# A change to a kernel

A Trainium2 kernel in Tile. Each change is traced through the code before it is run; then its result is given, and at the end why.

## The inputs

The reference program's inputs, by name, type and shape:

~~~text
x: float32 [4, 1024, 512]
ctx_1024: float32 [4, 1024, 512]
L0_xattn_Wq: float32 [512, 512]
L0_xattn_Wk: float32 [512, 512]
L0_xattn_Wv: float32 [512, 512]
L0_xattn_bv: float32 [512]
L0_xattn_Wo: float32 [512, 512]
L0_xattn_bo: float32 [512]
L0_ffn_controller: float32 [512, 32, 4]
L0_ffn_f1: float32 [512, 32, 4, 32]
L0_ffn_bias: float32 [32, 4, 32]
L0_ffn_f2: float32 [32, 4, 32, 512]
~~~

## The kernel

This version passes the check below.

~~~python
import math
from collections import deque
from contextlib import ExitStack
import concourse.bass as bass
import concourse.tile as tile
from concourse import mybir
from concourse.bass import ds, ts
from concourse.masks import make_identity
from concourse._compat import with_exitstack
F32 = mybir.dt.float32
BF16 = mybir.dt.bfloat16
AF = mybir.ActivationFunctionType
ALU = mybir.AluOpType
AX = mybir.AxisListType
PSUM = bass.MemoryType.PSUM
P = 128
EPS = 1e-5
NEG = -3.0e38
def layernorm_stats(nc, pool, x, n, eps_exp):
    stats = pool.tile([P, n, 6], F32, tag="ln_stats", name="ln_stats")
    mv = pool.tile([P, n, 2], F32, tag="ln_mv", name="ln_mv")
    rstd = pool.tile([P, n], F32, tag="ln_rstd", name="ln_rstd")
    for i in range(n):
        nc.vector.bn_stats(stats[:, i, :], x[:, i, :])
        nc.vector.bn_aggr(mv[:, i, :], stats[:, i, :])
    nc.vector.tensor_scalar_add(rstd, mv[:, :, 1], EPS)
    nc.gpsimd.tensor_tensor(rstd, rstd, eps_exp[:, :n], ALU.pow)
    return mv, rstd
@with_exitstack
def attention_phase(
    ctx: ExitStack, tc, consts, x, ctxT, wqT, wkT, wvT, bv, woT, bo, ctrl, tie, x2_dram, routed
):
    nc = tc.nc
    ident, ident16, mhalf = consts
    B, D, S = ctxT.shape
    HD = 32
    NC = D // P
    NT = S // P
    R = P // HD
    HS = 512
    scale = 1.0 / math.sqrt(HD)
    NU = B * NC
    LARGE, SMALL, TURN = 0.86, 0.11, 0.2
    now, dve, act, bank = [0.0], [0.0], [0.0], [0.0]
    read = deque([0.0] * 3)
    def given(engine, cost):
        engine[0] = max(engine[0], now[0] + 0.2) + cost
        return engine[0]
    def scores_free():
        return max(read[0], read[1]) + 0.1
    def scores_given(work, engine, cost):
        now[0] = max(now[0], scores_free()) + work
        for _ in range(2):
            read.popleft()
            read.append(given(engine, cost))
    opool = ctx.enter_context(tc.tile_pool(name="attn_out", bufs=1))
    units = ExitStack()
    wpool = units.enter_context(tc.tile_pool(name="attn_w", bufs=1))
    cpool = units.enter_context(tc.tile_pool(name="attn_ctx", bufs=3))
    kvpool = units.enter_context(tc.tile_pool(name="attn_kv", bufs=3))
    qpool = units.enter_context(tc.tile_pool(name="attn_q", bufs=2))
    ppool = units.enter_context(tc.tile_pool(name="attn_p", bufs=6))
    apool = units.enter_context(tc.tile_pool(name="attn_acc", bufs=4))
    spool = units.enter_context(tc.tile_pool(name="attn_small", bufs=2))
    ps_s = units.enter_context(tc.tile_pool(name="ps_s", bufs=3, space=PSUM))
    ps_av = units.enter_context(tc.tile_pool(name="ps_av", bufs=1, space=PSUM))
    ps_m = units.enter_context(tc.tile_pool(name="ps_m", bufs=1, space=PSUM))
    weights = {}
    def load_weight(key, src):
        w = (opool if key == "o" else wpool).tile([P, NC, D], F32, tag=f"w_{key}", name=f"w_{key}")
        nc.sync.dma_start(w, src.rearrange("(c p) n -> p c n", p=P))
        weights[key] = w
    cts, xnTs = {}, {}
    def load_ctx(b, half):
        ct = cpool.tile([P, NC, HS], F32, tag="ct", name=f"ct_{b}_{half}")
        nc.sync.dma_start(ct, ctxT[b, :, ts(half, HS)].rearrange("(c p) t -> p c t", p=P))
        cts[b, half] = ct
    def load_step(b, half):
        load_ctx(b, half)
        return
        yield
    aside = deque()
    x_t = x.rearrange("b (h t p) d -> b h p t d", p=P, t=4)
    def ln_steps(b):
        held, ready, stats = {}, {}, {}
        def load(half):
            if half == 0:
                xnTs[b] = qpool.tile([P, NC, S], F32, tag="xnT", name=f"xnT_{b}", bufs=1)
            xt = qpool.tile([P, 4, D], F32, tag="xt", name=f"xt_{b}_{half}", bufs=1)
            nc.sync.dma_start(xt, x_t[b, half])
            held[half] = xt
        def measure(half, i):
            if i == 0:
                stats[half] = (
                    spool.tile([P, 6], F32, tag="ln_stats", name=f"ln_stats_{b}_{half}"),
                    spool.tile([P, 4, 2], F32, tag="ln_mv", name=f"ln_mv_{b}_{half}"),
                    spool.tile([P, 4], F32, tag="ln_rstd", name=f"ln_rstd_{b}_{half}"),
                )
            st, mv, rstd = stats[half]
            nc.vector.bn_stats(st, held[half][:, i, :])
            nc.vector.bn_aggr(mv[:, i, :], st)
            given(dve, 1.0)
            if i == 3:
                nc.vector.tensor_scalar_add(rstd, mv[:, :, 1], EPS)
                nc.gpsimd.tensor_tensor(rstd, rstd, mhalf, ALU.pow)
        def center(t):
            half, i = divmod(t, 4)
            st, mv, rstd = stats[half]
            xn = qpool.tile([P, D], F32, tag="xn", name=f"xn_{b}_{t}")
            nc.vector.tensor_scalar(
                xn, held[half][:, i, :], mv[:, i, 0:1], rstd[:, i : i + 1],
                ALU.subtract, ALU.mult,
            )
            given(dve, 0.6)
            ready[t] = xn
        def prepare(half):
            for i in range(4):
                aside.append(lambda i=i: measure(half, i))
            aside.append(lambda: None)
            aside.append(lambda: center(4 * half))
        def step(t):
            while t not in ready:
                aside.popleft()()
            if t % 4 < 3:
                center(t + 1)
            xn = ready.pop(t)
            px = single([P, NC, P], f"px_{b}_{t}")
            for c in range(NC):
                nc.tensor.transpose(px[:, c, :], xn[:, ts(c, P)], ident)
            yield 4 * SMALL, act, 0.6
            nc.scalar.copy(xnTs[b][:, :, ts(t, P)], px)
        return load, prepare, step
    ks, vs, qs = {}, {}, {}
    first = [True]
    def single(shape, name):
        if first[0]:
            return ps_s.tile(shape, F32, tag="sc", name=name)
        return ps_m.tile(shape, F32, tag="pm", name=name)
    def kq_steps(u):
        b, hc = divmod(u, NC)
        def k_step(half):
            if half == 0:
                ks[u] = kvpool.tile([P, S], F32, tag="kT", name=f"kT_{u}")
            pk = single([P, HS], f"pk_{u}_{half}")
            for c in range(NC):
                nc.tensor.matmul(
                    pk, lhsT=weights["k"][:, c, ts(hc, P)], rhs=cts[b, half][:, c, :],
                    start=(c == 0), stop=(c == NC - 1),
                )
                yield (LARGE,) if c < NC - 1 else (LARGE, act, 0.6)
            nc.scalar.copy(ks[u][:, ts(half, HS)], pk)
        def q_step(half):
            if half == 0:
                qs[u] = kvpool.tile([P, S], F32, tag="qT", name=f"qT_{u}")
            pq = single([P, HS], f"pq_{u}_{half}")
            for c in range(NC):
                nc.tensor.matmul(
                    pq, lhsT=weights["q"][:, c, ts(hc, P)], rhs=xnTs[b][:, c, ts(half, HS)],
                    start=(c == 0), stop=(c == NC - 1),
                )
                yield (LARGE,) if c < NC - 1 else (LARGE, act, 0.6)
            nc.scalar.activation(qs[u][:, ts(half, HS)], pq, AF.Copy, scale=scale)
        return [q_step(0), q_step(1)], [k_step(0), k_step(1)]
    def v_steps(u):
        b, hc = divmod(u, NC)
        def v_step(half):
            if half == 0:
                vs[u] = kvpool.tile([P, NT, P], F32, tag="v", name=f"v_{u}", bufs=2)
            pv = single([P, 4, P], f"pv_{u}_{half}")
            for t in range(4):
                for c in range(NC):
                    nc.tensor.matmul(
                        pv[:, t, :], lhsT=cts[b, half][:, c, ts(t, P)],
                        rhs=weights["v"][:, c, ts(hc, P)],
                        start=(c == 0), stop=(c == NC - 1),
                    )
                yield (LARGE,) if t < 3 else (LARGE, dve, 0.7)
            nc.vector.tensor_tensor(
                vs[u][:, ts(half, 4), :], pv,
                bv_sb[:, ts(hc, P)].unsqueeze(1).to_broadcast([P, 4, P]), ALU.add,
            )
        return [v_step(0), v_step(1)]
    atTs = {}
    residuals = {}
    def load_residual(b, t):
        xt = opool.tile([P, D], F32, tag="xr", name=f"xr_{b}_{t}", bufs=3)
        nc.sync.dma_start(xt, x[b, ts(t, P), :])
        nc.gpsimd.tensor_tensor(xt, xt, bo_sb, ALU.add)
        residuals[b, t] = xt
    moments = opool.tile([P, B * NT, 2], F32, tag="moments", name="moments")
    def measure_row(b, t, x2):
        st = opool.tile([P, 6], F32, tag="row_stats", name=f"row_stats_{b}_{t}", bufs=2)
        nc.vector.bn_stats(st, x2)
        nc.vector.bn_aggr(moments[:, b * NT + t, :], st)
        given(dve, 1.0)
    def o_step(b, t, ahead=None):
        if (b, t) not in residuals:
            load_residual(b, t)
        if ahead:
            load_residual(*ahead)
        po = ps_m.tile([P, D], F32, tag="pm", name=f"po_{b}_{t}")
        for c in range(NC):
            nc.tensor.matmul(
                po, lhsT=atTs[b * NC + c][:, ts(t, P)], rhs=weights["o"][:, c, :],
                start=(c == 0), stop=(c == NC - 1),
            )
            yield (LARGE,) if c < NC - 1 else (LARGE, dve, 0.7)
        xt = residuals.pop((b, t))
        nc.vector.tensor_tensor(xt, po, xt, ALU.add)
        nc.sync.dma_start(x2_dram[ds(b * S + t * P, P), :], xt)
        aside.append(lambda: measure_row(b, t, xt))
    masks = []
    for name, base in (("first", 0), ("strict", -1)):
        m = wpool.tile([P, P], BF16, tag=f"mask_{name}", name=f"mask_{name}")
        nc.gpsimd.memset(m, 0.0)
        nc.gpsimd.affine_select(
            out=m, in_=m, compare_op=ALU.is_ge, fill=NEG, base=base,
            pattern=[[-(P + 2), P]], channel_multiplier=P + 1,
        )
        masks.append(m)
    ones16 = wpool.tile([P, P], BF16, tag="ones16", name="ones16")
    nc.gpsimd.memset(ones16, 1.0)
    pick = wpool.tile([P, 4, HD], F32, tag="pick", name="pick")
    spread = wpool.tile([P, 4, P], F32, tag="spread", name="spread")
    nc.gpsimd.memset(pick, 0.0)
    for g in range(4):
        for m in range(g, HD, 4):
            nc.gpsimd.memset(pick[:, g, m : m + 1], 1.0)
        nc.vector.tensor_copy(
            spread[:, g, :].rearrange("p (r m) -> p r m", m=HD),
            ident.rearrange("p (r m) -> p r m", m=HD)[:, :, g : g + 1].to_broadcast([P, R, HD]),
        )
    mxs_tiles = []
    for n in range(2):
        m = wpool.tile([P, 4, R, HD], BF16, tag=f"mxs{n}", name=f"mxs{n}")
        nc.vector.memset(m, 0.0)
        mxs_tiles.append(m)
    nms, mxTs = {}, {}
    pieces = [(i, c0, min(HS, (i + 1) * P - c0)) for i in range(NT) for c0 in range(0, (i + 1) * P, HS)]
    def score_piece(u, k):
        i, c0, n = pieces[k]
        kT, qT = ks[u], qs[u]
        half = i // 4
        if (u, half) not in nms:
            nms[u, half] = spool.tile([P, 2, 4, R], F32, tag=f"nm{half}", name=f"nm_{u}_{half}")
        nm = nms[u, half]
        scs = [
            ps_s.tile([P, 2, HS], F32, tag="sc", name=f"sc_{u}_{k}_{g}") for g in range(2)
        ]
        diag = c0 + n == (i + 1) * P
        for r in range(R):
            rr = ds(r * HD, HD)
            nc.tensor.matmul(
                scs[r // 2][:, r % 2, :n], lhsT=qT[rr, ts(i, P)], rhs=kT[rr, ds(c0, n)],
                start=True, stop=not diag,
            )
        if diag:
            for r in range(R):
                nc.tensor.matmul(
                    scs[r // 2][:, r % 2, ds(n - P, P)], lhsT=ident16,
                    rhs=masks[0 if i == 0 else 1], start=False, stop=True,
                )
        scores_given(LARGE * n / HS + (0.45 if diag else 0.1), dve, 0.15 + 2.1e-3 * n)
        for g in range(2):
            nc.vector.tensor_reduce(
                nm[:, c0 // HS, i % 4, ts(g, 2)], scs[g][:, :, :n], AX.X, ALU.max, negate=True
            )
    def split_maxima(u, half):
        nm = nms.pop((u, half))
        if half == 1:
            nc.vector.tensor_tensor(nm[:, 0], nm[:, 0], nm[:, 1], ALU.min)
        mxs = mxs_tiles[half]
        n = nm[:, 0]
        nc.vector.tensor_copy(mxs[:, :, :, 0], n)
        rest = spool.tile([P, 4, R], F32, tag="rest", name=f"rest_{u}_{half}")
        nc.vector.tensor_tensor(rest, n, mxs[:, :, :, 0], ALU.subtract)
        nc.vector.tensor_copy(mxs[:, :, :, 1], rest)
        nc.vector.tensor_tensor(rest, rest, mxs[:, :, :, 1], ALU.subtract)
        nc.vector.tensor_copy(mxs[:, :, :, 2], rest)
        given(dve, 1.0)
        yield None
        pt = ps_m.tile([P, 4, P], BF16, tag="pm", name=f"pmx_{u}_{half}")
        for i in range(4):
            nc.tensor.transpose(pt[:, i, :], mxs[:, i].rearrange("p r m -> p (r m)"), ident16)
        yield 0.3, dve, 0.4
        mxT = spool.tile([P, HS], BF16, tag=f"mxT{half}", name=f"mxT_{u}_{half}", bufs=1 + half)
        nc.vector.tensor_copy(mxT, pt.rearrange("p i q -> p (i q)"))
        mxTs[u, half] = mxT
    blocks = [(h, j) for h in range(2) for j in range(4 * (h + 1))]
    prs, accs, avs = {}, {}, {}
    def first_query(h, j):
        return max(0, j - 4 * h) * P
    def key_block(u, k):
        h, j = blocks[k]
        kT, qT, mxT = ks[u], qs[u], mxTs[u, h]
        q0 = first_query(h, j)
        n = HS - q0
        scs = [
            ps_s.tile([P, 2, HS], F32, tag="sc", name=f"st_{u}_{k}_{g}") for g in range(2)
        ]
        for r in range(R):
            rr = ds(r * HD, HD)
            nc.tensor.matmul(
                scs[r // 2][:, r % 2, :n], lhsT=kT[rr, ts(j, P)],
                rhs=qT[rr, ds(h * HS + q0, n)], start=True, stop=False,
            )
        for r in range(R):
            rr = ds(r * HD, HD)
            nc.tensor.matmul(
                scs[r // 2][:, r % 2, :n], lhsT=ones16[rr, :], rhs=mxT[rr, ds(q0, n)],
                start=False, stop=True,
            )
        scores_given(1.07 * n / HS + 0.22, act, 0.2 + 1.8e-3 * n)
        prs[u, k] = []
        for g in range(2):
            pr = ppool.tile([P, 2, HS], F32, tag="pr", name=f"pr_{u}_{k}_{g}")
            nc.scalar.activation(pr[:, :, :n], scs[g][:, :, :n], AF.Exp)
            if j >= 4 * h:
                d = pr[:, :, :P]
                nc.gpsimd.affine_select(
                    out=d, in_=d, compare_op=ALU.is_ge, fill=0.0, base=0 if j == 0 else -1,
                    pattern=[[0, 2], [P + 1, P]], channel_multiplier=-(P + 2),
                )
            prs[u, k].append(pr)
    def add_sums(u, k, g, engine):
        h, j = blocks[k]
        q0 = first_query(h, j)
        n = HS - q0
        pr = prs[u, k][g]
        if j == 1:
            acc = apool.tile([P, 2, HS], F32, tag="acc", name=f"acc_{u}_{h}_{g}")
            accs[u, h, g] = acc
            before = prs[u, k - 1][g]
            if q0:
                engine.tensor_copy(acc[:, :, :q0], before[:, :, :q0])
            engine.tensor_tensor(acc[:, :, q0:], before[:, :, q0:], pr[:, :, :n], ALU.add)
        elif j > 1:
            acc = accs[u, h, g][:, :, q0:]
            engine.tensor_tensor(acc, acc, pr[:, :, :n], ALU.add)
        if engine is nc.vector and j:
            given(dve, 0.1 + 2.2e-3 * n)
    def weigh_values(u, k):
        h, j = blocks[k]
        q0 = first_query(h, j)
        last = 4 * (h + 1) - 1
        if j == 0:
            avs[u, h] = ps_av.tile([P, HS], F32, tag="av", name=f"av_{u}_{h}")
        pr = prs[u, k]
        for r in range(R):
            rr = ds(r * HD, HD)
            nc.tensor.matmul(
                avs[u, h][rr, q0:], lhsT=vs[u][:, j, rr], rhs=pr[r // 2][:, r % 2, : HS - q0],
                start=(j == 0), stop=(j == last),
            )
        now[0] += LARGE * (HS - q0) / HS + 0.14
        if j == last:
            given(act, 0.6)
            raw = qpool.tile([P, HS], F32, tag="raw", name=f"raw_{u}_{h}", bufs=1)
            nc.scalar.copy(raw, avs.pop((u, h)))
            avs[u, h] = raw
        if k:
            prs.pop((u, k - 1), None)
    def normalize(u, h):
        pd = ps_m.tile([P, P], F32, tag="pm", name=f"pd_{u}_{h}")
        for g in range(4):
            for r in range(R):
                nc.tensor.matmul(
                    pd[ds(r * HD, HD), :], lhsT=pick[:, g, :],
                    rhs=accs[u, h, r // 2][:, r % 2, ts(g, P)],
                    start=(g == 0), stop=(g == 3),
                )
        yield 0.9, dve, 1.0
        rd = spool.tile([P, P], F32, tag="rd", name=f"rd_{u}_{h}")
        nc.vector.reciprocal(rd, pd)
        yield None
        pb = ps_m.tile([P, 4, P], F32, tag="pm", name=f"pb_{u}_{h}")
        for g in range(4):
            nc.tensor.matmul(pb[:, g, :], lhsT=spread[:, g, :], rhs=rd, start=True, stop=True)
        yield 4 * 2 * SMALL, dve, 0.7
        if h == 0:
            atTs[u] = opool.tile([P, S], F32, tag="atT", name=f"atT_{u}", bufs=7)
        nc.vector.tensor_tensor(
            atTs[u][:, ts(h, HS)], avs.pop((u, h)), pb.rearrange("p g q -> p (g q)"), ALU.mult
        )
    fill, soon, done = deque(), deque(), set()
    open_step, owed = [None], [0.0]
    def run(step):
        for part in step:
            if part:
                now[0] += part[0]
    def advance(step):
        part = next(step, None)
        if part is None:
            return False
        now[0] += part[0]
        owed[0] -= part[0]
        if len(part) == 1:
            return True
        bank[0] = given(part[1], part[2])
        more = next(step, "end")
        if more is None:
            soon.append((now[0] + 1.5, step))
        return False
    def choose(force):
        for i in range(len(soon)):
            if soon[i][0] <= now[0] or (force and not fill):
                step = soon[i][1]
                del soon[i]
                return step
        return fill.popleft()[1] if fill else None
    def slot(credit, until=0.0):
        owed[0] += credit
        if owed[0] > 0 or now[0] < until:
            now[0] += TURN
        while owed[0] > 0 or now[0] < until:
            if open_step[0] is None:
                if now[0] < bank[0]:
                    return
                open_step[0] = choose(False)
                if open_step[0] is None:
                    return
            if not advance(open_step[0]):
                open_step[0] = None
    def one_part():
        if open_step[0] is None:
            open_step[0] = choose(True)
        if not advance(open_step[0]):
            open_step[0] = None
    def named(steps, costs, *names):
        def noted(step, name):
            yield from step
            done.add(name)
        for step, cost, name in zip(steps, costs, names):
            fill.append((cost, noted(step, name)))
    def ensure(*names):
        while not done.issuperset(names):
            one_part()
    def begin(step, wait):
        next(step)
        soon.append((now[0] + wait, step))
    ln_load, ln_prepare, ln_step = ln_steps(0)
    load_ctx(0, 0)
    load_weight("k", wkT)
    ln_load(0)
    load_weight("v", wvT)
    bv_sb = wpool.tile([P, D], F32, tag="bv", name="bv_sb")
    nc.sync.dma_start(bv_sb, bv.partition_broadcast(P))
    load_weight("q", wqT)
    load_ctx(0, 1)
    q_first, k_first = kq_steps(0)
    v_first = v_steps(0)
    for half in range(2):
        ln_prepare(half)
        while aside:
            aside.popleft()()
        run(k_first[half])
        run(v_first[half])
        for t in range(4 * half, 4 * half + 4):
            run(ln_step(t))
        if half == 0:
            ln_load(1)
            load_weight("o", woT)
            bo_sb = opool.tile([P, D], F32, tag="bo", name="bo_sb")
            nc.sync.dma_start(bo_sb, bo.partition_broadcast(P))
        run(q_first[half])
    first[0] = False
    def o_todo(b, t0, t1):
        return [o_step(b, t, ahead=(b, t + 1) if t + 1 < NT else None) for t in range(t0, t1)]
    def add(kind, u, steps, cost=4 * LARGE, first=0):
        named(steps, [cost] * len(steps), *((kind, u, first + n) for n in range(len(steps))))
    STEPS = len(blocks)
    LAG = 2
    pending, sums = deque(), deque()
    next_ln = None
    for half in range(2):
        done.update((kind, 0, half) for kind in "qkv")
    for u in range(-1, NU):
        b, hc = divmod(u, NC)
        q_todo, k_todo = kq_steps(u + 2) if u + 2 < NU else ([], [])
        v_todo = v_steps(u + 1) if 0 < u + 1 < NU else []
        more = 0 <= b < B - 1
        rows, r0 = [], 0
        if b > 0:
            if hc == 0:
                load_residual(b - 1, 0)
            ends = (3, 6, 8, 8) if more else (2, 4, 8, 8)
            r0 = ends[hc - 1] if hc else 0
            rows = o_todo(b - 1, r0, ends[hc])
        if more and hc == 1:
            next_ln = ln_steps(b + 1)
            next_ln[0](0)
            aside.append(lambda: None)
            next_ln[1](0)
            load_ctx(b + 1, 0)
            add("q", u + 2, q_todo)
            add("v", u + 1, v_todo)
            add("k", u + 2, k_todo)
            add("o", b - 1, rows, first=r0)
            add("x", b + 1, [next_ln[2](t) for t in range(4)], 4 * SMALL)
        elif more and hc == 2:
            ensure(("x", b + 1, 3))
            next_ln[0](1)
            aside.append(lambda: None)
            next_ln[1](1)
            add("q", u + 2, q_todo[:1])
            add("v", u + 1, v_todo)
            add("c", b + 1, [load_step(b + 1, 1)], 0.0)
            add("k", u + 2, k_todo[:1])
            add("o", b - 1, rows, first=r0)
            add("x", b + 1, [next_ln[2](t) for t in range(4, NT)], 4 * SMALL, first=4)
            add("k", u + 2, k_todo[1:], first=1)
            add("q", u + 2, q_todo[1:], first=1)
        else:
            add("q", u + 2, q_todo)
            add("v", u + 1, v_todo)
            add("k", u + 2, k_todo)
            add("o", b - 1, rows, first=r0)
        total = sum(cost for cost, _ in fill) + 4.0
        owed[0] = 0.0
        for k in range(STEPS):
            if u + 1 < NU:
                if k in (0, 4):
                    ensure(("q", u + 1, k // 4), ("k", u + 1, k // 4))
                score_piece(u + 1, k)
                if k == 4:
                    begin(split_maxima(u + 1, 0), 3.0)
                if k == STEPS - 1:
                    begin(split_maxima(u + 1, 1), 3.0)
            weighed = False
            slot(total / (2 * STEPS), scores_free() if u >= 0 else 0.0)
            if u >= 0 and len(pending) == LAG and now[0] < scores_free():
                pending.popleft()()
                weighed = True
            if u >= 0:
                h, j = blocks[k]
                while (u, h) not in mxTs:
                    one_part()
                key_block(u, k)
            if sums:
                sums.popleft()()
            if aside:
                aside.popleft()()
            if len(pending) == LAG and not weighed:
                pending.popleft()()
            if u >= 0:
                def add_first(u=u, k=k):
                    add_sums(u, k, 0, nc.vector)
                def weigh(u=u, k=k):
                    h, j = blocks[k]
                    ensure(("v", u, j // 4))
                    weigh_values(u, k)
                    if j == 4 * (h + 1) - 1:
                        if h == 0 and NC <= u and u % NC == NC - 1:
                            ensure(("o", u // NC - 1, NT - 1))
                        soon.append((now[0], normalize(u, h)))
                add_sums(u, k, 1, nc.gpsimd)
                sums.append(add_first)
                pending.append(weigh)
            slot(total / (2 * STEPS), scores_free() if u + 1 < NU else 0.0)
    while sums:
        sums.popleft()()
    while pending:
        pending.popleft()()
    while soon or fill or open_step[0]:
        one_part()
    while aside:
        aside.popleft()()
    units.close()
    ES, T = P, 32
    QN = 4
    NQ = B * S // (QN * P)
    rpool = ctx.enter_context(tc.tile_pool(name="route", bufs=2, reuse_waits="tile"))
    lpool = ctx.enter_context(tc.tile_pool(name="route_last", bufs=2, reuse_waits="tile"))
    xpool = ctx.enter_context(tc.tile_pool(name="route_x", bufs=2, reuse_waits="tile"))
    ps_o = ctx.enter_context(tc.tile_pool(name="ps_ro", bufs=2, space=PSUM, reuse_waits="tile"))
    ps_x = ctx.enter_context(tc.tile_pool(name="ps_rx", bufs=3, space=PSUM, reuse_waits="tile"))
    ps_l = ctx.enter_context(tc.tile_pool(name="ps_rl", bufs=2, space=PSUM, reuse_waits="tile"))
    xn_dram, perm_dram, permT_dram = routed
    ctrl_sb = rpool.tile([P, NC, ES], F32, tag="ctrl", name="ctrl_sb", bufs=1)
    nc.sync.dma_start(ctrl_sb, ctrl.rearrange("(c p) e -> p c e", p=P))
    tie_sb = rpool.tile([P, T], F32, tag="tie", name="tie_sb", bufs=1)
    nc.sync.dma_start(tie_sb, tie)
    rstd = opool.tile([P, B * NT], F32, tag="rstd", name="rstd")
    tokens, turned, chosen = {}, {}, {}
    LAST = NQ - NT // QN
    def load_tokens(q):
        if q < LAST:
            tokens[q] = xpool.tile([P, QN, D], F32, tag="x2", name=f"x2_{q}")
            nc.sync.dma_start(
                tokens[q], x2_dram[ts(q, QN * P), :].rearrange("(t p) d -> p t d", p=P)
            )
    def last_row(t):
        q, i = LAST + t // QN, t % QN
        if i == 0:
            tokens[q] = lpool.tile([P, QN, D], F32, tag="x2l", name=f"x2_{q}")
        if t + 1 < NT:
            load_residual(B - 1, t + 1)
        po = ps_o.tile([P, D], F32, tag="po", name=f"po_{B - 1}_{t}")
        for c in range(NC):
            nc.tensor.matmul(
                po, lhsT=atTs[(B - 1) * NC + c][:, ts(t, P)], rhs=weights["o"][:, c, :],
                start=(c == 0), stop=(c == NC - 1),
            )
        x2 = tokens[q][:, i, :]
        nc.vector.tensor_tensor(x2, po, residuals.pop((B - 1, t)), ALU.add)
        nc.sync.dma_start(x2_dram[ds((B - 1) * S + t * P, P), :], x2)
        measure_row(B - 1, t, x2)
    def roots(q0, q1):
        r = rstd[:, q0 * QN : q1 * QN]
        nc.vector.tensor_scalar_add(r, moments[:, q0 * QN : q1 * QN, 1], EPS)
        for q in range(q0, q1):
            rq = rstd[:, ts(q, QN)]
            nc.gpsimd.tensor_tensor(rq, rq, mhalf, ALU.pow)
    def normalize_tokens(q):
        for i in range(QN):
            xn, t = tokens[q][:, i, :], q * QN + i
            nc.vector.tensor_scalar(
                xn, xn, moments[:, t, 0:1], rstd[:, t : t + 1], ALU.subtract, ALU.mult
            )
        nc.sync.dma_start(
            xn_dram[ts(q, QN * P), :].rearrange("(t p) d -> p t d", p=P), tokens[q]
        )
    def turn_tokens(q, i):
        if i == 0:
            turned[q] = rpool.tile([P, NC, QN * P], F32, tag="xnT", name=f"xnT2_{q}")
        px = ps_x.tile([P, NC, P], F32, tag="px", name=f"px2_{q}_{i}")
        for c in range(NC):
            nc.tensor.transpose(px[:, c, :], tokens[q][:, i, ts(c, P)], ident)
        nc.scalar.copy(turned[q][:, :, ts(i, P)], px)
    def choose_tokens(q):
        pl = ps_l.tile([ES, QN * P], F32, tag="pl", name=f"pl_{q}")
        for c in range(NC):
            nc.tensor.matmul(
                pl, lhsT=ctrl_sb[:, c, :], rhs=turned[q][:, c, :],
                start=(c == 0), stop=(c == NC - 1),
            )
        ng = QN * P // T
        lg = rpool.tile([ES, ng, T], F32, tag="lg", name=f"lg_{q}")
        mx = rpool.tile([ES, ng], F32, tag="mx", name=f"mx_{q}")
        nc.vector.tensor_tensor(
            lg, pl.rearrange("e (g t) -> e g t", t=T),
            tie_sb.unsqueeze(1).to_broadcast([ES, ng, T]), ALU.add,
        )
        nc.vector.tensor_reduce(mx, lg, AX.X, ALU.max)
        nc.vector.tensor_tensor(lg, lg, mx.unsqueeze(2).to_broadcast([ES, ng, T]), ALU.is_equal)
        chosen[q] = lg.rearrange("e g t -> e (g t)")
        nc.sync.dma_start(permT_dram[:, ts(q, QN * P)], chosen[q])
    def return_choice(q):
        pp = ps_x.tile([P, QN, ES], F32, tag="px", name=f"pp_{q}")
        for i in range(QN):
            nc.tensor.transpose(pp[:, i, :], chosen[q][:, ts(i, P)], ident)
        perm = rpool.tile([P, QN, ES], F32, tag="perm", name=f"perm_{q}")
        nc.scalar.copy(perm, pp)
        nc.sync.dma_start(
            perm_dram[ts(q, QN * P), :].rearrange("(t p) e -> p t e", p=P), perm
        )
    load_tokens(0)
    load_tokens(1)
    load_residual(B - 1, 0)
    roots(0, LAST)
    normalize_tokens(0)
    for n in range(NQ + 2):
        for i in range(QN):
            if n < NQ:
                turn_tokens(n, i)
            if i == 1 and 0 < n <= NQ:
                choose_tokens(n - 1)
        if n + 2 < LAST:
            load_tokens(n + 2)
        if n + 1 < NQ:
            normalize_tokens(n + 1)
        if n > 1:
            return_choice(n - 2)
        for t in range(2 * n, min(2 * n + 2, NT)):
            last_row(t)
        if 2 * n + 2 == NT:
            roots(LAST, NQ)
@with_exitstack
def ffn_phase(ctx: ExitStack, tc, consts, x2_dram, routed, f1, biasT, f2, out):
    nc = tc.nc
    ident, _, mhalf = consts
    N, D = x2_dram.shape
    ES, F, T = 128, 32, 32
    G = N // T
    NT = N // P
    NC = D // P
    NQ = ES // 4
    GH = G // 2
    xn_dram, perm_dram, permT_dram = routed
    def pool(stack, name, bufs, **kwargs):
        return stack.enter_context(tc.tile_pool(name=name, bufs=bufs, reuse_waits="tile", **kwargs))
    keep = pool(ctx, "ffn_keep", 1)
    inner = keep.tile([P, NQ, G], F32, tag="inner", name="inner")
    bias_sb = keep.tile([P, NQ], F32, tag="bias", name="bias_sb")
    nc.sync.dma_start(bias_sb, biasT)
    with ExitStack() as first:
        dpools = [pool(first, "ffn_disp1", 1)]
        f1pool = pool(first, "ffn_f1", 4)
        xpool = pool(first, "ffn_rows", 3)
        ppool = pool(first, "ffn_perm", 1)
        dpools.insert(0, pool(first, "ffn_disp0", 1))
        ps_d = pool(first, "ps_d", 4, space=PSUM)
        ps_i = pool(first, "ps_i", 4, space=PSUM)
        TH = NT // 2
        NK = 8
        QB = NQ // NK
        perms = ppool.tile([P, NT, ES], F32, tag="perm", name="perm")
        perm_v = perm_dram.rearrange("(t p) e -> p t e", p=P)
        xn_v = xn_dram.rearrange("(t p) d -> p t d", p=P)
        def load_rows(c, half):
            xn = xpool.tile([P, TH, P], F32, tag="xn", name=f"xn_{c}_{half}")
            nc.sync.dma_start(xn, xn_v[:, ts(half, TH), ts(c, P)])
            return xn
        def load_f1(c, k):
            f1k = f1pool.tile([P, 2 * QB * P], F32, tag="f1", name=f"f1_{c}_{k}")
            nc.sync.dma_start(f1k, f1[ts(c, P), ts(k, 2 * QB * P)])
            return f1k
        def dispatch(c, xn, disp, tb):
            half, tb = divmod(tb, 4)
            disp_v = disp[:, :, ts(half, GH)].rearrange("p e (r t) -> p r e t", r=4)
            pds = [
                ps_d.tile([P, 4, ES], F32, tag="pd", name=f"pd_{half}_{c}_{tb}_{r}")
                for r in range(4)
            ]
            for i in range(4):
                t = tb * 4 + i
                for r in range(4):
                    nc.tensor.matmul(
                        pds[r][:, i, :],
                        lhsT=xn[ts(r, T), t, :],
                        rhs=perms[ts(r, T), half * TH + t, :],
                        start=True, stop=True,
                    )
            for r in range(4):
                dst = disp_v[:, r, :, ts(tb, 4)]
                src = pds[r].rearrange("p t e -> p e t")
                if r % 2 == 0:
                    nc.vector.tensor_copy(dst, src)
                else:
                    nc.scalar.copy(dst, src)
        def products(c, disp, f1k, k):
            pi = ps_i.tile([P, QB, G], F32, tag="pi", name=f"pi_{c}_{k}")
            for q in range(QB):
                nq = k * QB + q
                for j in range(4):
                    nc.tensor.matmul(
                        pi[ts(j, F), q, :],
                        lhsT=f1k[:, ds(((k % 2 * QB + q) * 4 + j) * F, F)],
                        rhs=disp[:, 16 * (nq // 4) + 4 * j + nq % 4, :],
                        start=True, stop=True,
                    )
            part = inner[:, ts(k, QB), :]
            if c == 0:
                for q in range(QB):
                    nq = k * QB + q
                    nc.scalar.activation(
                        inner[:, nq, :], pi[:, q, :], AF.Identity, bias=bias_sb[:, nq : nq + 1]
                    )
            else:
                nc.vector.tensor_tensor(part, pi, part, ALU.add)
            if c == NC - 1:
                nc.scalar.activation(part, part, AF.Relu)
        before = None
        order = {mybir.EngineType.PE, mybir.EngineType.DVE, mybir.EngineType.Activation}
        with tc.manual_schedule(engines=order):
            for c in range(NC + 1):
                if c < NC:
                    disp = dpools[c % 2].tile([P, ES, G], F32, tag="disp", name=f"disp_{c}")
                for n in range(NK):
                    if c < NC:
                        if c == 0 and n % 4 == 0:
                            half = n // 4
                            nc.sync.dma_start(
                                perms[:, ts(half, TH), :], perm_v[:, ts(half, TH), :]
                            )
                        if n % 4 == 0:
                            xn = load_rows(c, n // 4)
                        dispatch(c, xn, disp, n)
                    if c:
                        if n % 2 == 0:
                            f1k = load_f1(c - 1, n // 2)
                        products(c - 1, before, f1k, n)
                before = disp
    with ExitStack() as second:
        f2pool = pool(second, "ffn_f2", 6)
        ypool = pool(second, "ffn_y", 1)
        xpool = pool(second, "ffn_x", 4)
        ps_y = pool(second, "ps_y", 6, space=PSUM)
        ps_o = pool(second, "ps_o", 2, space=PSUM)
        permT = ypool.tile([ES, N], F32, tag="permT", name="permT")
        nc.sync.dma_start(permT, permT_dram)
        DQ, NM = f2.shape[0], f2.shape[1]
        DW = D // DQ
        x2_v = x2_dram.rearrange("(a t p) d -> a p t d", p=P, t=4)
        out_v = out.rearrange("(a t p) d -> a p t d", p=P, t=4)
        def evict(on_vector, dst, src):
            if on_vector:
                nc.vector.tensor_copy(dst, src)
            else:
                nc.scalar.copy(dst, src)
        def second_layer(dq, m, y):
            f2t = f2pool.tile([P, 4, DW], F32, tag="f2", name=f"f2_{dq}_{m}")
            nc.sync.dma_start(f2t, f2[dq, m])
            pys = [ps_y.tile([G, 4, DW], F32, tag="py", name=f"py_{dq}_{m}_{j}") for j in range(4)]
            for i in range(4):
                for j in range(4):
                    nc.tensor.matmul(
                        pys[j][:, i, :], lhsT=inner[ts(j, F), 4 * m + i, :],
                        rhs=f2t[ts(j, F), i, :], start=True, stop=True,
                    )
            for j in range(4):
                evict(
                    j == 0 or (j == 2 and dq == 0), y[:, :, ds(16 * m + 4 * j, 4)],
                    pys[j].rearrange("g i d -> g d i"),
                )
        def turn(dq, k, y, yT):
            pt = ps_y.tile([ES, 4, G], F32, tag="py", name=f"pt_{dq}_{k}")
            for i in range(4):
                nc.tensor.transpose(pt[:, i, :], y[:, 4 * k + i, :], ident)
            evict(k % 2 == 0, yT[:, :, ts(k, 4)], pt.rearrange("e i g -> e g i"))
        def combine(dq, a, yT):
            xt = xpool.tile([P, 4, DW], F32, tag="xr", name=f"xr_{dq}_{a}")
            nc.sync.dma_start(xt, x2_v[a, :, :, ts(dq, DW)])
            po = ps_o.tile([P, 4, DW], F32, tag="po", name=f"po2_{dq}_{a}")
            for i in range(4):
                t = 4 * a + i
                for r in range(4):
                    nc.tensor.matmul(
                        po[ts(r, T), i, :], lhsT=permT[:, ds(t * P + r * T, T)],
                        rhs=yT[:, (t // 16) * GH + r * 16 + t % 16, :], start=True, stop=True,
                    )
            nc.vector.tensor_tensor(xt, po, xt, ALU.add)
            nc.gpsimd.dma_start(out_v[a, :, :, ts(dq, DW)], xt)
        yT = None
        order = {mybir.EngineType.PE, mybir.EngineType.DVE, mybir.EngineType.Activation}
        with tc.manual_schedule(engines=order):
            for dq in range(DQ + 1):
                before = yT
                if dq < DQ:
                    y = ypool.tile([G, DW, ES], F32, tag="y", name=f"y_{dq}")
                for m in range(NM):
                    if dq < DQ:
                        second_layer(dq, m, y)
                    if dq:
                        combine(dq - 1, m, before)
                if dq < DQ:
                    yT = ypool.tile([ES, G, DW], F32, tag="yT", name=f"yT_{dq}")
                    for k in range(DW // 4):
                        turn(dq, k, y, yT)
@with_exitstack
def xattn_ffn(ctx: ExitStack, tc, x, ctxT, wqT, wkT, wvT, bv, woT, bo, ctrl, f1, biasT, f2, tie, out):
    nc = tc.nc
    B, S, D = x.shape
    N = B * S
    cpool = ctx.enter_context(tc.tile_pool(name="consts", bufs=1))
    dram = ctx.enter_context(tc.tile_pool(name="scratch", bufs=1, space=bass.MemoryType.DRAM))
    ident = cpool.tile([P, P], F32, tag="ident", name="ident")
    make_identity(nc, ident)
    ident16 = cpool.tile([P, P], BF16, tag="ident16", name="ident16")
    nc.vector.tensor_copy(ident16, ident)
    mhalf = cpool.tile([P, 4], F32, tag="mhalf", name="mhalf")
    nc.gpsimd.memset(mhalf, -0.5)
    consts = (ident, ident16, mhalf)
    x2_dram = dram.tile([N, D], F32, tag="x2d", name="x2_dram")
    routed = (
        dram.tile([N, D], F32, tag="xn2d", name="xn2_dram"),
        dram.tile([N, P], F32, tag="permd", name="perm_dram"),
        dram.tile([P, N], F32, tag="permTd", name="permT_dram"),
    )
    engines = {
        mybir.EngineType.PE, mybir.EngineType.DVE, mybir.EngineType.Activation, mybir.EngineType.Pool
    }
    with tc.manual_schedule(engines=engines):
        attention_phase(
            tc, consts, x, ctxT, wqT, wkT, wvT, bv, woT, bo, ctrl, tie, x2_dram, routed
        )
    ffn_phase(tc, consts, x2_dram, routed, f1, biasT, f2, out)
def kernel(**inputs):
    import numpy as np
    import concourse.bacc as bacc
    from concourse.bass_utils import run_bass_kernel_spmd
    a = {k.replace("L0_", ""): np.asarray(v) for k, v in inputs.items()}
    B, S, D = a["x"].shape
    tie = np.arange(32, dtype=np.float32) * (np.float32(1e-6) / np.float32(31))
    arrays = {
        "x": a["x"],
        "ctxT": a["ctx_1024"].transpose(0, 2, 1),
        "wqT": a["xattn_Wq"].T,
        "wkT": a["xattn_Wk"].T,
        "wvT": a["xattn_Wv"].T,
        "bv": a["xattn_bv"],
        "woT": a["xattn_Wo"].T,
        "bo": a["xattn_bo"],
        "ctrl": a["ffn_controller"].reshape(D, 8, 4, 4).transpose(0, 1, 3, 2).reshape(D, 128),
        "f1": a["ffn_f1"].reshape(D, 4096),
        "biasT": a["ffn_bias"].reshape(32, 128).T,
        "f2": a["ffn_f2"].reshape(8, 4, 128, 4, 128).transpose(3, 0, 2, 1, 4),
        "tie": np.broadcast_to(tie, (128, 32)),
    }
    arrays = {f"in_{k}_dram": np.ascontiguousarray(v) for k, v in arrays.items()}
    nc = bacc.Bacc("TRN2", target_bir_lowering=False, num_devices=1)
    args = [
        nc.dram_tensor(k, v.shape, mybir.dt.from_np(v.dtype), kind="ExternalInput").ap()
        for k, v in arrays.items()
    ]
    out = nc.dram_tensor("out_dram", (B * S, D), F32, kind="ExternalOutput").ap()
    with tile.TileContext(nc) as tc:
        xattn_ffn(tc, *args, out)
    r = run_bass_kernel_spmd(nc, [arrays], core_ids=[0])
    return r.results[0]["out_dram"].reshape(B, S, D)
~~~

## The check

Each version is built for the chip and then run in the instruction-level simulator with its race detector on. The run must end, and the outputs must be finite and agree with the reference within bounds. A version can fail by a data race, a semaphore race, a deadlock, NaN or inf, wrong values, a read of memory that it has not written, or a refusal by the build. The simulator fills memory that was never written with NaN and refuses most reads of bytes that still belong to an earlier tile. Tile gives a tile its slot at its first write; tiles of one tag take their slots in the order in which the code first writes them, while other ready work may be reordered; a deadlock over slots is found when the kernel is built.

## Change 1, to the kernel above

~~~diff
--- before.py
+++ after.py
@@ -28,7 +28,7 @@
     return mv, rstd
 @with_exitstack
 def attention_phase(
-    ctx: ExitStack, tc, consts, x, ctxT, wqT, wkT, wvT, bv, woT, bo, ctrl, tie, x2_dram, routed
+    ctx: ExitStack, tc, consts, x, ctxT, wqT, wkT, wvT, bv, woT, bo, ctrl, tie, x2_dram, inverse_dram, routed
 ):
     nc = tc.nc
     ident, ident16, mhalf = consts
@@ -194,6 +194,8 @@
         nc.vector.bn_aggr(moments[:, b * NT + t, :], st)
         given(dve, 1.0)
     def o_step(b, t, ahead=None):
+        while not done.issuperset(("at", b * NC + c, t // 4) for c in range(NC)):
+            aside.popleft()()
         if (b, t) not in residuals:
             load_residual(b, t)
         if ahead:
@@ -221,15 +223,10 @@
     ones16 = wpool.tile([P, P], BF16, tag="ones16", name="ones16")
     nc.gpsimd.memset(ones16, 1.0)
     pick = wpool.tile([P, 4, HD], F32, tag="pick", name="pick")
-    spread = wpool.tile([P, 4, P], F32, tag="spread", name="spread")
     nc.gpsimd.memset(pick, 0.0)
     for g in range(4):
         for m in range(g, HD, 4):
             nc.gpsimd.memset(pick[:, g, m : m + 1], 1.0)
-        nc.vector.tensor_copy(
-            spread[:, g, :].rearrange("p (r m) -> p r m", m=HD),
-            ident.rearrange("p (r m) -> p r m", m=HD)[:, :, g : g + 1].to_broadcast([P, R, HD]),
-        )
     mxs_tiles = []
     for n in range(2):
         m = wpool.tile([P, 4, R, HD], BF16, tag=f"mxs{n}", name=f"mxs{n}")
@@ -361,6 +358,12 @@
         if k:
             prs.pop((u, k - 1), None)
     def normalize(u, h):
+        direct = (u, h) == (NU - 1, 1)
+        def multiply(rows):
+            if h == 0:
+                atTs[u] = opool.tile([P, S], F32, tag="atT", name=f"atT_{u}", bufs=7)
+            nc.vector.tensor_tensor(atTs[u][:, ts(h, HS)], avs.pop((u, h)), rows, ALU.mult)
+            done.add(("at", u, h))
         pd = ps_m.tile([P, P], F32, tag="pm", name=f"pd_{u}_{h}")
         for g in range(4):
             for r in range(R):
@@ -372,16 +375,34 @@
         yield 0.9, dve, 1.0
         rd = spool.tile([P, P], F32, tag="rd", name=f"rd_{u}_{h}")
         nc.vector.reciprocal(rd, pd)
+        if not direct:
+            n = 2 * u + h
+            nc.sync.dma_start(inverse_dram[ts(n, P), :], rd)
+            rows = qpool.tile([P, 4, P], F32, tag="inverse", name=f"inverse_{u}_{h}", bufs=1)
+            for r in range(R):
+                nc.sync.dma_start(
+                    rows[ds(r * HD, HD), :, :],
+                    inverse_dram[ds(n * P + r * HD, 4), :].partition_broadcast(HD),
+                )
+            aside.append(lambda: None)
+            aside.append(lambda: (multiply(rows.rearrange("p g q -> p (g q)")), given(dve, 0.7)))
+            return
+        spread = ppool.tile([P, 2, HS], F32, tag="pr", name="spread")[:, 0].rearrange(
+            "p (g c) -> p g c", g=4
+        )
+        for g in range(4):
+            nc.vector.tensor_copy(
+                spread[:, g, :].rearrange("p (r m) -> p r m", m=HD),
+                ident.rearrange("p (r m) -> p r m", m=HD)[:, :, g : g + 1].to_broadcast(
+                    [P, R, HD]
+                ),
+            )
         yield None
         pb = ps_m.tile([P, 4, P], F32, tag="pm", name=f"pb_{u}_{h}")
         for g in range(4):
             nc.tensor.matmul(pb[:, g, :], lhsT=spread[:, g, :], rhs=rd, start=True, stop=True)
         yield 4 * 2 * SMALL, dve, 0.7
-        if h == 0:
-            atTs[u] = opool.tile([P, S], F32, tag="atT", name=f"atT_{u}", bufs=7)
-        nc.vector.tensor_tensor(
-            atTs[u][:, ts(h, HS)], avs.pop((u, h)), pb.rearrange("p g q -> p (g q)"), ALU.mult
-        )
+        multiply(pb.rearrange("p g q -> p (g q)"))
     fill, soon, done = deque(), deque(), set()
     open_step, owed = [None], [0.0]
     def run(step):
@@ -862,6 +883,7 @@
     nc.gpsimd.memset(mhalf, -0.5)
     consts = (ident, ident16, mhalf)
     x2_dram = dram.tile([N, D], F32, tag="x2d", name="x2_dram")
+    inverse_dram = dram.tile([2 * B * (D // P) * P, P], F32, tag="inversed", name="inverse_dram")
     routed = (
         dram.tile([N, D], F32, tag="xn2d", name="xn2_dram"),
         dram.tile([N, P], F32, tag="permd", name="perm_dram"),
@@ -872,7 +894,7 @@
     }
     with tc.manual_schedule(engines=engines):
         attention_phase(
-            tc, consts, x, ctxT, wqT, wkT, wvT, bv, woT, bo, ctrl, tie, x2_dram, routed
+            tc, consts, x, ctxT, wqT, wkT, wvT, bv, woT, bo, ctrl, tie, x2_dram, inverse_dram, routed
         )
     ffn_phase(tc, consts, x2_dram, routed, f1, biasT, f2, out)
 def kernel(**inputs):
~~~

### Trace

1. The diff, hunk by hunk.
   - The `attention_phase` signature gains `inverse_dram`.
   - `o_step` gains a `while` that pops `aside` until `("at", ...)` names are in `done`.
   - The early `spread` tile (`wpool`, 2 KiB a partition) and its four copies go.
   - `normalize` gains `direct` and `multiply(rows)`. The non-direct path writes `rd` to `inverse_dram`, reads four rows per head into `rows` (`qpool`, tag `inverse`, bufs=1, 2 KiB), and appends two entries to `aside`. The direct path builds `spread` in a tile of tag `pr`.
   - The old multiply becomes `multiply(...)`.
   - `xattn_ffn` adds the DRAM tile and passes it.

2. Shapes. The ffn views imply D=512, so NC=4. `pi` of [P, 4, G] F32 in one 2 KiB bank gives G=128, so N=4096, and with S=1024 (`ctx_1024`), B=4 and NU=16. `inverse_dram` is [2·4·4·128, 128] = [4096, 128]. The index n = 2u+h runs 0..30, since the direct half writes no block, and `ts(30, P)` ends at 3968. In bounds.

3. Do the broadcast rows carry the values `pb` carried? `pick[:, g, m]` is 1 for m = g, g+4, ..., so `rd[r*32+m]` holds the inverse for head r and query group m%4. Rows r*32+0..3 are groups 0..3, and the DMA repeats them over 32 partitions as [32, 4, 128]. The old `spread[:, g, r*32+m]` selected row r*32+g. Same values.

4. Could the reads of `inverse_dram` pass its write? The Trainium skill's DMA page says that a DMA which reads what another wrote needs the first one's completion semaphore, since a shared queue does not order them. `inverse_dram` is a Tile DRAM tile like `x2_dram`, so Tile tracks the write and the overlapping reads and emits that wait. Closed.

5. Space: 2 KiB leaves `wpool`, 2 KiB enters `qpool`. The direct `spread` has the shape of every `pr` tile, and uses its first half, all four groups written before the matmul. It is requested after `pending` and `sums` are drained, so the earlier `pr` readers are already traced. Closed.

6. Could `o_step` pop an empty `aside`? `normalize(u, h)` enters `soon` with time `now[0]`, already due, and `choose` takes due `soon` entries before `fill`. Row steps for t<4 need half 0 of the previous batch's last unit, queued a unit earlier. Steps for t≥4 are added at hc=1 or later, after that unit's half 1 was queued at k=1 of hc=0. A chosen non-direct `normalize` runs to its end before another step opens. The entry is therefore in `aside` or has run. Closed.

7. Does the last unit find `atTs[15]` in the direct multiply? Half 0's entry is appended around k=5 or 6, with up to six pops left by k=11. Little else is in `aside` then, since hc=3 of the last batch adds no rows. It probably runs in time, though the margin depends on the time model.

8. Who else waits on the delayed multiply? `multiply` is the last reader of `avs.pop((u, h))`, which is the tile
   `raw = qpool.tile([P, HS], F32, tag="raw", name=f"raw_{u}_{h}", bufs=1)`.
   One slot. The first write of the next `raw`, `nc.scalar.copy(raw, avs.pop((u, h)))`, must wait for the previous half's multiply. Before the change that multiply came from the `soon` queue; now it stands at the end of `aside`, of which one entry runs per k.
   - Quiet unit, u=0 h=0: weigh of k=3 runs in step 5, normalize soon after, the two entries pop around k=6 to 8, and the next `raw` comes at step 1 of u=1. Fine.
   - Half 1 with an empty `aside`: weigh of k=11 runs in step 1 of the next unit, the entries pop around k=2 to 4, and `raw` comes in step 5. Fine, narrowly.

9. Now u=1 (b=0, hc=1, `more` true). Before the k loop, `aside.append(lambda: None)` and `next_ln[1](0)` run; `prepare` appends four `measure`, one empty entry and one `center`. That is seven entries, with any leftovers ahead of them.
   - `pending` holds weigh(0,10) and weigh(0,11). Step 0 runs the first, step 1 the second, which queues normalize(0,1). Its two entries land behind all seven.
   - Pops: k=0 empty, k=1..4 the measures, k=5 empty, k=6 `center`, k=7 the new empty entry, k=8 multiply(0,1) at the earliest.
   - weigh(1,3), j=3=last for h=0, runs in step 5. It writes raw_1_0, three steps before multiply(0,1) is traced.

10. Does something empty `aside` sooner? `ln_step` pops in `while t not in ready`, but its "x" steps stand in `fill` behind two q, two v and two k steps of 3.44 each. With total = 20.64+1.76+4 = 26.4, a slot's credit is 1.1; by step 5 about 12 units are spent, hardly past the fourth step. No `ensure` before step 5 names "x". `o_step` does not exist for b=0. So the order of step 9 holds.

11. Can the engines still get past it? `tc.manual_schedule(engines=engines)` covers PE, DVE, Activation and Pool, so their order is the traced one.
    - ACT: the copy into raw_1_0 (step 5) waits for the slot of raw_0_1, which is free only after multiply(0,1). Behind it on ACT stand the `Exp` of key_block(1,6) in step 6 and later ones.
    - DVE: before multiply(0,1) in step 8 stands, from step 7, `add_sums(1, 6, 0, nc.vector)`, with blocks[6] = (1, 2), j=2. It reads `prs[1, 6][0]`, written by that `Exp`.
    - Circle: copy of raw_1_0 → multiply(0,1) → add_sums(1,6) → Exp(1,6) → copy of raw_1_0. ScalarE and VectorE are strict FIFO by the Trainium skill's PSUM page, so neither steps over. The circle uses no timing beyond step 10.

12. Remaining place: `inverse` also has one slot, and `rows` for (1,0) may be requested before multiply(0,1). That adds a wait on the same late multiply.

13. Weighing. Values, bounds, DRAM order and space hold. The fault met first is the single `raw` slot: its release moved behind the layernorm entries of `aside`, and the next write is traced ahead of that release on in-order engines. The expected result is a cycle over slots, found when the kernel is built. The remaining doubt is whether manual scheduling pins DVE order as strictly as taken here.

Verdict before the run: it deadlocks (chance of passing: 13 in 100).

### Result

The version deadlocked.

~~~text
DeadlockException: Deadlock detected!
Tile ct_1_1_1974 (needed by I-1975, InstDMACopy from kernel.py::76) is waiting for a slot of tag 'ct' of pool 'attn_ctx' (bufs=3); all of that tag's slots are held by ct_0_0_160, ct_0_1_173, ct_1_0_1013.
Tile xr_0_3_3220 (needed by I-3221, InstDMACopy from kernel.py::187) is waiting for a slot of tag 'xr' of pool 'attn_out' (bufs=3); all of that tag's slots are held by xr_0_0_2720, xr_0_1_3133, xr_0_2_3177.
Tile xt_1_1_1597 (needed by I-1598, InstDMACopy from kernel.py::90) is waiting for a slot of tag 'xt' of pool 'attn_q' (bufs=1); all of that tag's slots are held by xt_1_0_1011.
Tile raw_1_0_1284 (needed by I-1285, InstTensorCopy from kernel.py::356) is waiting for a slot of tag 'raw' of pool 'attn_q' (bufs=1); all of that tag's slots are held by raw_0_1_1100.
Tile av_1_1_1342 (needed by I-1343, InstMatmult from kernel.py::348) is waiting for a slot of tag 'av' of pool 'ps_av' (bufs=1); all of that tag's slots are held by av_1_0_1166.
Tile inverse_1_0_1337 (needed by I-1338, InstDMACopy from kernel.py::383) is waiting for a slot of tag 'inverse' of pool 'attn_q' (bufs=1); all of that tag's slots are held by inverse_0_1_1125.
If the tiles on a line above must be live at the same time, raise bufs= for their tag or give some of them another tag.
  line 929, in kernel: with tile.TileContext(nc) as tc:
~~~

## Trying a fix

Steps 8 to 11 found it: `raw_1_0` waits for `raw_0_1`, whose last reader, `multiply(0,1)`, is traced later behind `aside`. Step 12's `inverse_1_0` shares that late release. A repair must trace the previous multiply before each `raw` copy; a guard in `weigh` covers both tags.

~~~diff
--- before.py
+++ after.py
@@ -570,4 +570,10 @@
                     h, j = blocks[k]
                     ensure(("v", u, j // 4))
+                    before = 2 * u + h - 1 if j == 4 * (h + 1) - 1 else -1
+                    while before >= 0 and ("at", *divmod(before, 2)) not in done:
+                        if aside:
+                            aside.popleft()()
+                        else:
+                            one_part()
                     weigh_values(u, k)
                     if j == 4 * (h + 1) - 1:
~~~

Before a half's `raw` copy, and so before its `normalize`, the previous half's multiply is now in the traced order; the single slots of `raw` and `inverse` close, as does the doubt of step 7. No bytes are added. The remaining risk is `xr`: its release by `measure_row` also stands in `aside`, where the two new entries can delay it past an in-order Pool add. The margin counted is about one step. Chance of passing: 77 in 100.

The patched version passed the check.

The pass confirms that one guard in `weigh` clears the reported deadlock; it also traces `multiply(15, 0)` before unit 15's last `raw` copy. The forecast's "must" is stricter than the need: the previous multiply could be traced after the `raw` copy, provided that it stands on VectorE ahead of all work which that copy holds up. The patched version was not run on a chip. It cures the fault and keeps the DRAM route, but gives up some spacing: layernorm entries ahead of a late multiply are popped in a burst. The forecast's one-step margin for `xr` is an estimate that this pass does not measure; `measure_row` still waits in `aside`, a place to watch.

## Why change 1 failed

The deciding rule is that a tag with `bufs=1` gets its next tile only after the last use of the previous one, so on ordered engines that use must not stand behind the next write or behind anything the write holds up. The single slot comes from `bufs=1` in the `qpool.tile` calls for `raw` and `inverse`; `attn_q` itself is declared with `bufs=2`.

Before the change, the multiply was the last part of a `normalize` step. `choose` takes such a step from `soon` ahead of `fill` once it is due, and no layernorm entry in `aside` could stand before it.

On a chip. The build stops while the instructions are being ordered, so no program exists and nothing reaches a chip.

The trace in hindsight. Step 9 decided it: seven entries ahead of two, and the copy traced three steps before the multiply. Step 12 named the second tag on the same release. Step 11 took the vector order as pinned by manual scheduling, and step 13 kept that as its doubt; the deadlock supports that it is pinned, though the message does not print the circle. Step 7 ("It probably runs in time") and the slot credits of step 10 rested on the time model, which runs while the code is traced. The error is raised at `with tile.TileContext(nc) as tc:`, on leaving that block, so the tracing likely ended without a missing `atTs` entry. The patched version no longer leans on those estimates for `raw` and `inverse`: it asks for the name in `done` instead of counting pops.

To carry over. When a change defers the last read of a `bufs=1` tile into a shared work queue, count the entries already in that queue at its fullest unit, and check that on its ordered engine the read does not stand behind the tag's next write or anything that waits for that write.
